# Layer-0 image key projection: one two-chunk job split into two wide-matmul jobs, with low halves assembled on the vector engine and job tables and pacing renumbered

A Trainium2 kernel in raw Bass, reviewed for correctness before it was run.

## The reference

~~~python
import numpy as np
import jax
import jax.numpy as jnp
def _softmax(x, axis=-1):
    return jax.nn.softmax(x, axis=axis)
def _gelu(x):
    return jax.nn.gelu(x, approximate=True)
def _silu(x):
    return jax.nn.silu(x)
def _sigmoid(x):
    return jax.nn.sigmoid(x)
def _layernorm(x, axis=-1, eps=1e-05):
    m = jnp.mean(x, axis=axis, keepdims=True)
    v = jnp.var(x, axis=axis, keepdims=True)
    return (x - m) / jnp.sqrt(v + eps)
def _scatter_add(tgt, idx, src, axis=0):
    return tgt.at[idx].add(src)
def _segment_sum(src, seg, n):
    return jax.ops.segment_sum(src, seg, n)
kernel_name = 'mk_xattn_seq_d2_seqx_r4_add196'
def setup_inputs(seed: int=0):
    np.random.seed(seed)
    _w = jnp.asarray
    def _rec_inputs():
        import jax
        import jax.numpy as jnp
        _rk = jax.random.key(seed)
        x = -0.0001108 + 0.9999 * jax.random.normal(jax.random.fold_in(_rk, 1), (8, 256, 320), jnp.float32)
        _lenS = 256 - jax.random.randint(jax.random.fold_in(_rk, 7), (8,), 0, max(1, 256 // 4) + 1, jnp.int32)
        _lenS2 = 256 - jax.random.randint(jax.random.fold_in(_rk, 8), (8,), 0, max(1, 256 // 4) + 1, jnp.int32)
        _ctx_2048P = jax.random.normal(jax.random.fold_in(_rk, 11), (8, 16, 512), jnp.float32)
        _ctx_2048c = jax.random.dirichlet(jax.random.fold_in(_rk, 511), 0.3 * jnp.ones((16,), jnp.float32), (8, 256))
        _ctx_2048t = jnp.einsum('bsk,bkd->bsd', _ctx_2048c, _ctx_2048P)
        _ctx_2048t = _ctx_2048t * jax.lax.rsqrt(jnp.mean(jnp.square(_ctx_2048t)) + 1e-12) * 0.953939
        ctx_2048 = -0.000395056 + 1.00006 * (_ctx_2048t + 0.3 * jax.random.normal(jax.random.fold_in(_rk, 611), (8, 256, 512), jnp.float32))
        fside_S_0 = jax.random.uniform(jax.random.fold_in(_rk, 12), (256,), jnp.float32, 0.0, 0.999706)
        return (x, ctx_2048, fside_S_0)
    x, ctx_2048, fside_S_0 = _rec_inputs()
    def _L0_xattn_setup():
        import jax, jax.numpy as jnp
        import numpy as np
        NUM_HEADS = 20
        TEXT_LEN = 77
        IP_SCALE = 1.0
        def _attend(q, k, v, sm_scale):
            scores = jnp.einsum('bhsd,bhld->bhsl', q, k) * sm_scale
            probs = jax.nn.softmax(scores, axis=-1)
            return jnp.einsum('bhsl,bhld->bhsd', probs, v)
        def _split_heads(x, h):
            b, s, c = x.shape
            return x.reshape(b, s, h, c // h).transpose(0, 2, 1, 3)
        def _merge_heads(x):
            b, h, s, d = x.shape
            return x.transpose(0, 2, 1, 3).reshape(b, s, h * d)
        key = jax.random.key(seed)
        ks = jax.random.split(key, 8)
        B, S, C, CC, L = (8, 1024, 320, 512, TEXT_LEN + 4)
        sd_q = 1.0 / np.sqrt(C)
        sd_kv = 1.0 / np.sqrt(CC)
        return {'hidden_states': jax.random.normal(ks[0], (B, S, C), jnp.float32), 'encoder_hidden_states': jax.random.normal(ks[1], (B, L, CC), jnp.float32), 'Wq': jax.random.normal(ks[2], (C, C), jnp.float32) * sd_q, 'Wk': jax.random.normal(ks[3], (C, CC), jnp.float32) * sd_kv, 'Wv': jax.random.normal(ks[4], (C, CC), jnp.float32) * sd_kv, 'Wk_ip': jax.random.normal(ks[5], (C, CC), jnp.float32) * sd_kv, 'Wv_ip': jax.random.normal(ks[6], (C, CC), jnp.float32) * sd_kv, 'Wo': jax.random.normal(ks[7], (C, C), jnp.float32) * sd_q, 'bo': jnp.zeros((C,), jnp.float32)}
    _L0_xattn_all = _L0_xattn_setup()
    _L0_xattn_in = {k: v for k, v in _L0_xattn_all.items() if k in ('Wq', 'Wk', 'Wv', 'Wk_ip', 'Wv_ip', 'Wo', 'bo')}
    del _L0_xattn_all
    def _L1_xattn_setup():
        import jax, jax.numpy as jnp
        import numpy as np
        HEADS = 20
        NUM_TOKENS = 4
        IP_SCALE = 1.0
        SEM_SCALE = 0.5
        RESCALE = 1.0
        EPS = 1e-12
        def _l2norm(x, axis=-1):
            n = jnp.sqrt(jnp.sum(x * x, axis=axis, keepdims=True))
            return x / jnp.maximum(n, EPS)
        key = jax.random.key(seed)
        ks = jax.random.split(key, 10)
        B, S, C = (2, 256, 320)
        T, E = (81, 512)
        inp = {'hidden_states': jax.random.normal(ks[0], (B, S, C), jnp.float32), 'encoder_hidden_states': jax.random.normal(ks[1], (B, T, E), jnp.float32), 'spatial_mask': jax.random.uniform(ks[2], (S,), jnp.float32), 'W_q': jax.random.normal(ks[3], (C, C), jnp.float32) * C ** (-0.5), 'W_k': jax.random.normal(ks[4], (E, C), jnp.float32) * E ** (-0.5), 'W_v': jax.random.normal(ks[5], (E, C), jnp.float32) * E ** (-0.5), 'W_k_ip': jax.random.normal(ks[6], (E, C), jnp.float32) * E ** (-0.5), 'W_v_ip': jax.random.normal(ks[7], (E, C), jnp.float32) * E ** (-0.5), 'W_out': jax.random.normal(ks[8], (C, C), jnp.float32) * C ** (-0.5), 'b_out': jnp.zeros((C,), jnp.float32)}
        return inp
    _L1_xattn_all = _L1_xattn_setup()
    _L1_xattn_in = {k: v for k, v in _L1_xattn_all.items() if k in ('W_q', 'W_k', 'W_v', 'W_k_ip', 'W_v_ip', 'W_out', 'b_out')}
    del _L1_xattn_all
    return {'x': x, 'ctx_2048': ctx_2048, 'fside_S_0': fside_S_0, 'L0_xattn_Wq': _L0_xattn_in['Wq'], 'L0_xattn_Wk': _L0_xattn_in['Wk'], 'L0_xattn_Wv': _L0_xattn_in['Wv'], 'L0_xattn_Wk_ip': _L0_xattn_in['Wk_ip'], 'L0_xattn_Wv_ip': _L0_xattn_in['Wv_ip'], 'L0_xattn_Wo': _L0_xattn_in['Wo'], 'L0_xattn_bo': _L0_xattn_in['bo'], 'L1_xattn_W_q': _L1_xattn_in['W_q'], 'L1_xattn_W_k': _L1_xattn_in['W_k'], 'L1_xattn_W_v': _L1_xattn_in['W_v'], 'L1_xattn_W_k_ip': _L1_xattn_in['W_k_ip'], 'L1_xattn_W_v_ip': _L1_xattn_in['W_v_ip'], 'L1_xattn_W_out': _L1_xattn_in['W_out'], 'L1_xattn_b_out': _L1_xattn_in['b_out']}
def reference(x, ctx_2048, fside_S_0, L0_xattn_Wq, L0_xattn_Wk, L0_xattn_Wv, L0_xattn_Wk_ip, L0_xattn_Wv_ip, L0_xattn_Wo, L0_xattn_bo, L1_xattn_W_q, L1_xattn_W_k, L1_xattn_W_v, L1_xattn_W_k_ip, L1_xattn_W_v_ip, L1_xattn_W_out, L1_xattn_b_out):
    import jax
    import jax.numpy as jnp
    def _L0_xattn_ref(hidden_states, encoder_hidden_states, Wq, Wk, Wv, Wk_ip, Wv_ip, Wo, bo):
        import jax, jax.numpy as jnp
        import numpy as np
        NUM_HEADS = 20
        TEXT_LEN = 77
        IP_SCALE = 1.0
        def _attend(q, k, v, sm_scale):
            scores = jnp.einsum('bhsd,bhld->bhsl', q, k) * sm_scale
            probs = jax.nn.softmax(scores, axis=-1)
            return jnp.einsum('bhsl,bhld->bhsd', probs, v)
        def _split_heads(x, h):
            b, s, c = x.shape
            return x.reshape(b, s, h, c // h).transpose(0, 2, 1, 3)
        def _merge_heads(x):
            b, h, s, d = x.shape
            return x.transpose(0, 2, 1, 3).reshape(b, s, h * d)
        residual = hidden_states
        B, S, C = hidden_states.shape
        H = NUM_HEADS
        D = C // H
        sm_scale = 1.0 / jnp.sqrt(jnp.asarray(D, hidden_states.dtype))
        text = encoder_hidden_states[:, :TEXT_LEN, :]
        ip = encoder_hidden_states[:, TEXT_LEN:, :]
        q = _split_heads(hidden_states @ Wq.T, H)
        k = _split_heads(text @ Wk.T, H)
        v = _split_heads(text @ Wv.T, H)
        out_text = _merge_heads(_attend(q, k, v, sm_scale))
        k_ip = _split_heads(ip @ Wk_ip.T, H)
        v_ip = _split_heads(ip @ Wv_ip.T, H)
        out_ip = _merge_heads(_attend(q, k_ip, v_ip, sm_scale))
        out = out_text + IP_SCALE * out_ip
        out = out @ Wo.T + bo
        return out + residual
    def _L1_xattn_ref(hidden_states, encoder_hidden_states, spatial_mask, W_q, W_k, W_v, W_k_ip, W_v_ip, W_out, b_out):
        import jax, jax.numpy as jnp
        import numpy as np
        HEADS = 20
        NUM_TOKENS = 4
        IP_SCALE = 1.0
        SEM_SCALE = 0.5
        RESCALE = 1.0
        EPS = 1e-12
        def _l2norm(x, axis=-1):
            n = jnp.sqrt(jnp.sum(x * x, axis=axis, keepdims=True))
            return x / jnp.maximum(n, EPS)
        B, S, C = hidden_states.shape
        H = HEADS
        Dh = C // H
        attn_scale = Dh ** (-0.5)
        residual = hidden_states
        text_ehs = encoder_hidden_states[:, :-NUM_TOKENS]
        ip_ehs = encoder_hidden_states[:, -NUM_TOKENS:]
        def heads(x):
            return x.reshape(B, -1, H, Dh).transpose(0, 2, 1, 3)
        q = heads(hidden_states @ W_q)
        k_t = heads(text_ehs @ W_k)
        v_t = heads(text_ehs @ W_v)
        scores_t = jnp.einsum('bhsd,bhtd->bhst', q, k_t) * attn_scale
        probs_t = jax.nn.softmax(scores_t, axis=-1)
        text_out = jnp.einsum('bhst,bhtd->bhsd', probs_t, v_t)
        text_out = text_out.transpose(0, 2, 1, 3).reshape(B, S, C)
        k_ip = heads(ip_ehs @ W_k_ip)
        v_ip = heads(ip_ehs @ W_v_ip)
        attn_scores = jnp.einsum('bhsd,bhnd->bhsn', q, k_ip) * attn_scale
        qsem = jnp.einsum('bhst,bte->bhse', probs_t, text_ehs)
        qsem = _l2norm(qsem)
        ip_n = _l2norm(ip_ehs)
        sem = jnp.einsum('bhse,bne->bhsn', qsem, ip_n)
        sem = jax.lax.stop_gradient(sem)
        fused = attn_scores + SEM_SCALE * sem
        probs_ip = jax.nn.softmax(fused, axis=-1)
        probs_ip = probs_ip * spatial_mask[None, None, :, None]
        ip_out = jnp.einsum('bhsn,bhnd->bhsd', probs_ip, v_ip)
        ip_out = ip_out.transpose(0, 2, 1, 3).reshape(B, S, C)
        out = text_out + IP_SCALE * ip_out
        out = out @ W_out + b_out
        out = out + residual
        return out / RESCALE
    x = _L0_xattn_ref(x, ctx_2048, L0_xattn_Wq, L0_xattn_Wk, L0_xattn_Wv, L0_xattn_Wk_ip, L0_xattn_Wv_ip, L0_xattn_Wo, L0_xattn_bo)
    x = _L1_xattn_ref(x, ctx_2048, fside_S_0, L1_xattn_W_q, L1_xattn_W_k, L1_xattn_W_v, L1_xattn_W_k_ip, L1_xattn_W_v_ip, L1_xattn_W_out, L1_xattn_b_out)
    return x
_drawn_inputs = setup_inputs
def setup_inputs(seed=0):
    import zlib
    import numpy as np
    out = dict(_drawn_inputs(seed))
    spreads = {'L0_xattn_bo': (0.0, 0.1), 'L1_xattn_b_out': (0.0, 0.1)}
    factors = {}
    for name, (base, spread) in spreads.items():
        noise = np.random.default_rng([zlib.crc32(name.encode()), seed]).standard_normal(out[name].shape)
        drawn = base * np.exp(spread * noise) if base else spread * noise
        out[name] = jnp.asarray(drawn.astype(out[name].dtype))
    for name, factor in factors.items():
        out[name] = (out[name] * factor).astype(out[name].dtype)
    return out
~~~

## The kernel before

This version passed the check below.

Parts that the change does not touch are left out, as marked.

~~~python
from contextlib import ExitStack
import numpy as np
import concourse.bass as bass
from concourse import mybir
F32 = mybir.dt.float32
F32R = mybir.dt.float32r
ALU = mybir.AluOpType
ACT = mybir.ActivationFunctionType
AX = mybir.AxisListType.X
B, S, C, E, H, D = 8, 256, 320, 512, 20, 16
U = 2 * B
TXT0 = 77
TXT1 = 252
NIP = 4
KEPT = 2
KC = 3
EC = 4
NG = 5
NP = H // 2
KROWS = 48
QROWS = 52
IROWS = 16
PR = 3
HR = 2
VS = 22
VW = H * VS + 10
CHUNK = (128, 128, 64)
PARTS = ((0, 1), (2,))
HALVES = (slice(0, 2), slice(2, 4))
JOBS = (("Qa", "Qb", "Kt", "Ka", "Kb", "KT", "V0", "V1", "V2"),
        ("Qa", "Qb", "Ka", "Kb", "V1", "V2", "G0", "G1"))
LOWS = (("Qa", "Qb", "Ka", "Kb", "KT"), ("Qa", "Qb", "Ka", "Kb", "G0", "G1"))
SIZE = {"Qa": 16, "Qb": 5, "Kt": 12, "KT": 3, "Ka": 24, "Kb": 8, "V0": 12, "V1": 12, "V2": 12, "G0": 4, "G1": 8}
PACE = ((13, 13, 12, 12, 11, 10, 10, 9, 8, 6), (12, 11, 11, 11, 10, 9, 9, 6, 5, 5))
FIRST = (14, 14, 14, 14, 9, 3, 2, 2, 2, 30)
LATE_MAX = ((0, 0), (1, 0))
PAIRS = (2, 1, 2, 1, 2, 1, 1, 0, 0, 0)
PAIRS_FIRST = (2, 1, 2, 1, 1, 1, 1, 1, 0, 0)
SHIFT = 7
IP_AT = ((1, 0), (1, 2))
def lay(u):
    return u // B
def job_no(u, job):
    before = 9 * u if u <= B else 9 * B + 8 * (u - B)
    return before + JOBS[lay(u)].index(job) + 1
def low_no(u, job):
    before = 5 * u if u <= B else 5 * B + 6 * (u - B)
    return before + LOWS[lay(u)].index(job) + 1
def norm_parts(u):
    return {g: (4 * g, 4 * g + 4) for g in range(NG)} if u == U - 1 else {3: (0, 16), 4: (16, H)}
def norms_no(u, g):
    return 2 * (u - B) + list(norm_parts(u)).index(g) + 1
def folded(u):
    return B <= u < U - 2
def closing_no(u):
    return u - (U - 2) + 1
def thirds(n):
    return n // 3, n // 3, n - 2 * (n // 3)
def plan(u, j):
    L, q = lay(u) if u >= 0 else 0, u * NP + j
    pace = () if u + 2 >= U else FIRST if u < 0 else PACE[lay(u + 2)]
    pieces = []
    if pace:
        before = sum(pace[:j])
        for n in thirds(pace[j]):
            ends = 0
            done = []
            for job in JOBS[lay(u + 2)]:
                ends += SIZE[job]
                if before < ends <= before + n:
                    done.append(job)
            before += n
            pieces.append([("bg", n)] + [("done", u + 2, job) for job in done])
    else:
        pieces = [[], [], []]
    many = PAIRS_FIRST if u < 0 else PAIRS
    pairs = [("max", u + 1, jj) for jj in range(sum(many[:j]), sum(many[:j + 1]))] if u + 1 < U else []
# ... lines 78 to 137 left out
    return out
def high_columns(m):
    return slice(128 * m, 128 * m + CHUNK[m])
def low_columns(m):
    return slice(C, C + 64) if m == 2 else slice(C + 64 + 128 * m, C + 192 + 128 * m)
LOW_PIECES = ((slice(0, 256), slice(C + 64, 2 * C)), (slice(256, C), slice(C, C + 64)))
# ... lines 144 to 150 left out
def build(nc, xT, cT, cipT, fs, Wq0, Wk0, Wv0, Wki0, Wvi0, Wo0, bo0,
          Wq1, Wk1, Wv1, Wki1, Wvi1, Wo1, bo1, ident_d, ind_d, hm_d, outT):
    with ExitStack() as ctx:
        def sb(name, shape, dt=F32):
            return ctx.enter_context(nc.sbuf_tensor(name, shape, dt))
        def ps(name):
            return ctx.enter_context(nc.psum_tensor(name, [128, 512], F32))
        def sem(name):
            return ctx.enter_context(nc.semaphore(name))
# ... lines 160 to 175 left out
        QP = [sb(f"QP{i}", [128, NP, 2, S], F32R) for i in range(2)]
        KP = [sb(f"KP{i}", [128, NP, S], F32R) for i in range(2)]
# ... lines 178 to 182 left out
        VX = [VX_all[:, VW * i:VW * i + VW] for i in range(3)]
        TI = VX_all[:, 0:4 * C].rearrange("p (r c n) -> p r c n", r=2, c=2)
        VY = [sb(f"VY{i}", [128, 2, VW]) for i in range(3)]
        VXh = [v[:, 0:H * VS].rearrange("p (h r) -> p h r", r=VS) for v in VX]
        VYh = [v[:, :, 0:H * VS].rearrange("p c (h r) -> p c h r", r=VS) for v in VY]
        P = sb("P", [128, PR, 2, 2, S])
        Y = sb("Y", [128, PR, 2, 2, S])
# ... lines 190 to 195 left out
        G = [flat(wkv)[:, 896 * i:896 * i + 896] for i in range(3)]
        PH = [flat(wkv)[:, 2688 + 1024 * i:2688 + 1024 * i + 1024].rearrange("p (c a s) -> p c a s", c=2, a=2) for i in range(HR)]
        Vs = [sb(f"Vs{i}", [128, 512]) for i in range(2)]
        O2 = sb("O2", [128, 2, 2, C])
        O = [O2[:, i] for i in range(2)]
# ... lines 201 to 209 left out
        ST = sb("ST", [128, 2, H, 6])
# ... lines 211 to 220 left out
        VB = VB_all[:, :].rearrange("p (n c) -> p n c", c=C)
# ... lines 222 to 247 left out
        qd = [[nc.dram_tensor(f"q{p}d{u}", shape, F32, kind="Internal").ap()
               for p, shape in enumerate(((2, 3, 128, S), (1, 3, 64, S)))] for u in range(U)]
        kd = [[nc.dram_tensor(f"k{p}d{u}", shape, F32, kind="Internal").ap()
               for p, shape in enumerate(((2, 3, 128, S), (1, 3, 64, S)))] for u in range(U)]
        cd = [nc.dram_tensor(f"cd{b}", (128, EC * 2 * S), F32, kind="Internal").ap() for b in range(B)]
        vipd = nc.dram_tensor("vipd", (B, NIP * C), F32, kind="Internal").ap()
        x1d = nc.dram_tensor("x1d", (C, B * S), F32, kind="Internal").ap()
# ... lines 255 to 282 left out
        def split_context(u):
            return u < B + KEPT
        def context_ready(u):
            return (lo_c, 4 * (u + 1)) if split_context(u) else (l_cc, 16 * (u - B - KEPT + 1))
        held = {}
# ... lines 288 to 291 left out
        def tensor_program(_):
# ... lines 293 to 296 left out
            def freed(what):
# ... lines 298 to 300 left out
                elif kind == "bg":
                    pe.wait_ge(ac_bg, job_no(a, what[2]))
                    if what[2] in LOWS[lay(a)]:
                        pe.wait_ge(dv_bg, low_no(a, what[2]))
                    if lay(a) and what[2] in ("V1", "V2"):
                        pe.wait_ge(dv_vg, 2 * (a - B) + 1 + (what[2] == "V2"))
                elif kind == "sc":
                    pe.wait_ge(ac_exp, 2 * a + what[2] + 1)
# ... lines 309 to 326 left out
                elif kind == "ip":
                    pe.wait_ge(*((ac_ip, 1), (ac_ip, 2), (dv_ip, 1), (dv_ip, 2), (dv_ip, 2), (ac_ip, 5))[a])
            def take(*what):
                bank = min((b for b in pool if id(b) not in held), key=lambda b: at.get(id(b), 0))
                if id(bank) in left:
# ... lines 332 to 335 left out
                return bank
            def give(bank, behind=0):
                clock[0] += 1
                at[id(bank)] = clock[0] + behind
# ... lines 340 to 363 left out
            def stacked512(W, ts):
                out = []
                for k in range(EC):
                    pair = [(both(W, k), chi[:, k, ts]), (W[:, k, high_columns(2)], clo[:, k, ts])]
                    out += pair if k < EC - 1 else pair[::-1]
                return out
            def keys512(W, m, ts):
                hs, ls = high_columns(m), low_columns(m)
                out = []
                for k in range(EC):
                    out += [(W[:, k, hs], chi[:, k, ts]), (W[:, k, hs], clo[:, k, ts]), (W[:, k, ls], chi[:, k, ts])]
                return out
            def pairs512(W, ms, ts):
                out = []
                for k in range(EC):
                    out += [(W[:, 0, k, ms], chi[:, k, ts]), (W[:, 0, k, ms], clo[:, k, ts]), (W[:, 1, k, ms], chi[:, k, ts])]
                return out
            def gram(bank, ch):
                ts, wide = slice(128 * ch, 128 * ch + 128), 384 + 128 * ch
                steps = []
                for k in range(EC):
                    whole = [(slice(0, wide), chi[:, k, ts], cc[:, k, :, :].rearrange("p z s -> p (z s)")[:, 0:wide])]
                    cross = [(slice(S, S + 128), clo[:, k, ts], chi[:, k, 0:128])] if ch else []
                    steps += whole + cross if k == 0 else cross + whole
                for n, (cols, l, r) in enumerate(steps):
                    made = mm(bank[:, cols], l, r, start=(n == 0), stop=(n == len(steps) - 1))
                    if n == len(steps) - 1:
                        made.then_inc(pe_bg, 1)
                        give(bank)
                    yield
            def prepare(u):
                L = lay(u)
                for part, chunks in enumerate(PARTS):
                    bank = take("bg", u, "Qa" if part == 0 else "Qb")
                    pe.wait_ge(lo_w[f"q{L}"], 1)
                    pe.wait_ge(lo_x, 3 * (u + 1))
                    if part == 1:
                        yield from chain(bank[:, 0:S], stacked320(wq, khi, klo), pe_bg, bank)
                    else:
                        for n, m in enumerate(chunks):
                            yield from chain(bank[:, n * S:n * S + S], pairs320(wq, m, khi, klo),
                                             *((pe_bg, bank) if m == chunks[-1] else ()))
                if L == 0:
                    bank = take("bg", u, "Kt")
                    pe.wait_ge(lo_w["k0"], 1)
                    pe.wait_ge(*context_ready(u))
                    for n, _ in enumerate(chain(bank[:, 0:C], [(c, w) for w, c in pairs512(wk, slice(0, C), slice(0, 128))], pe_bg, bank)):
                        yield
                        if n == 5:
                            pe.wait_ge(lo_w["k0"], 2)
                for part, chunks in enumerate(PARTS):
                    bank = take("bg", u, "Ka" if part == 0 else "Kb")
                    pe.wait_ge(*((lo_w["k1"], 2) if L else (lo_w["ki0"], 2)))
                    pe.wait_ge(*context_ready(u))
                    lo = 0 if L else TXT0 - 1
                    if part == 1:
                        yield from chain(bank[:, lo:S], stacked512(wki, slice(lo, S)), pe_bg, bank)
                    else:
                        for n, m in enumerate(chunks):
                            yield from chain(bank[:, n * S + lo:n * S + S], keys512(wki, m, slice(lo, S)),
                                             *((pe_bg, bank) if m == chunks[-1] else ()))
                if L == 0:
                    bank = take("bg", u, "KT")
                    pe.wait_ge(ac_bg, job_no(u, "Kt"))
                    pe.wait_ge(l_w["ident"], 16)
                    for m in range(KC):
                        made = nc.tensor.transpose(bank[0:CHUNK[m], 78 * m:78 * m + TXT0],
                                                   kt[0:TXT0, 128 * m:128 * m + CHUNK[m]], ident[0:TXT0, 0:TXT0])
                        if m == KC - 1:
                            made.then_inc(pe_bg, 1)
                            give(bank)
                        yield
                for job, ch, w in (("V0", 0, wv), ("V1", 0, wvi), ("V2", 1, wvi))[L:]:
                    bank = take("bg", u, job)
                    if L:
                        pe.wait_ge(lo_w["v1"], 2)
                        pe.wait_ge(dv_ic, u - B + 1)
                    else:
                        pe.wait_ge(lo_w["v0" if job == "V0" else "vi0"], 1)
                    ts = slice(128 * ch, 128 * ch + 128)
                    n = C + NIP * L
# ... lines 445 to 462 left out
            def shift_rows(u):
                R = 2 * H if lay(u) == 0 else H
# ... lines 465 to 492 left out
            def quad(q, dst):
# ... lines 494 to 497 left out
                pe.wait_ge(ac_ph, 2 * k + 2)
                pe.wait_ge(ac_bg, job_no(u, "G1"))
                pe.wait_ge(dv_bg, low_no(u, "G1"))
                jobs = ((0, 0), (512, 0), (256, 1), (640, 1)) if dst == 0 else ((128, 0), (384, 1), (768, 1))
                for n, (col, src) in enumerate(jobs):
# ... lines 503 to 505 left out
            def weigh(u, g):
                L, i = lay(u), u % 3
                last = u * NP + 2 * g + 1
                pe.wait_ge(ac_exp, 2 * last + 2)
                pe.wait_ge(ac_bg, job_no(u, "V2"))
                pe.wait_ge(dv_set, 2)
                if L == 0:
# ... lines 513 to 568 left out
            def output(u, part):
                L = lay(u)
                bank = take("op", u, part)
                pe.wait_ge(lo_w[f"o{L}"], 1)
                pe.wait_ge(ac_ot, 2 * u + 2)
                pe.wait_ge(dv_ot, 2 * u + 2)
# ... lines 575 to 582 left out
                for n, m in enumerate(PARTS[part]):
                    M = CHUNK[m]
# ... lines 585 to 598 left out
            def last_image(u):
                pe.wait_ge(ac_wt, closing_no(u))
                pe.wait_ge(ac_mb, closing_no(u))
                for m in range(KC):
                    mm(bank_of["op", u, m][0:CHUNK[m], 0:S], Mb[:, m * 128:m * 128 + CHUNK[m]], wT[:, :],
                       start=False, stop=True).then_inc(pe_op, 1)
            def image_values(u):
                bank = take("mb", u)
                pe.wait_ge(dv_bd, closing_no(u))
                pe.wait_ge(lo_w["o1"], 1)
                out = bank[0:H * NIP, 0:C]
                for k in range(KC):
# ... lines 611 to 617 left out
            def image_tokens(part):
                if part == 0:
# ... lines 620 to 629 left out
                    pe.wait_ge(dv_set, 3)
                    mm(bank[:, 0:128], ones, cs[:, 128:256], start=True, stop=True).then_inc(pe_ip, 1)
                    give(bank)
                else:
                    pe.wait_ge(dv_set, 4)
                    for i in range(2):
                        bank = take("ip", 3 + i)
                        pe.wait_ge(ac_ip, i + 1)
                        for m in range(KC):
                            M = CHUNK[m]
# ... lines 640 to 642 left out
                    bank = take("ip", 5)
                    mm(bank[0:B * NIP, 0:C], stack, parts[1], start=True, stop=True).then_inc(pe_ip, 1)
                    give(bank)
            def repeat(n):
# ... lines 647 to 698 left out
        def store(engine, dma, u, job, part, planes, dram, signal):
            for tile, zs, lows in planes:
                engine.wait_ge(ac_bg, job_no(u, job))
                if lows:
                    engine.wait_ge(dv_bg, low_no(u, job))
                if part == 0:
                    for z in range(3)[zs]:
# ... lines 706 to 726 left out
        def load_keys(engine, dma, u, m):
            i, js = u % 2, slice(4 * m, min(4 * m + 4, NP))
            engine.wait_ge(l_k, 80 * (u + 1))
            if u >= 2:
                engine.wait_ge(pe_sc, 2 * ((u - 2) * NP + js.stop))
# ... lines 732 to 746 left out
        def scalar_program(_):
            ac = Once(nc.scalar)
            act = nc.scalar.activation
            def copy(out, src):
                return act(out, src, ACT.Copy)
            def split_x(u):
                ac.wait_ge(l_x, 32 * (u + 1))
                ac.wait_ge(l_k, 80 * u)
                if u:
                    ac.wait_ge(pe_bg, job_no(u - 1, "Qb"))
                for k in range(KC):
                    copy(khi[0:CHUNK[k], k, :], xin[0:CHUNK[k], k, :]).then_inc(ac_x, 1)
            def split_c(u):
                ac.wait_ge(l_c, 16 * (u + 1))
                if u:
                    ac.wait_ge(pe_bg, job_no(u - 1, JOBS[lay(u - 1)][-1]))
                ac.wait_ge(l_cs, 16 * (min(u, B) - KEPT))
                for k in range(EC):
                    copy(chi[:, k, :], c_sb[:, k, :]).then_inc(ac_c, 1)
            def split_w(W, src, landed, ks=slice(None)):
                ac.wait_ge(*landed)
                copy(W[:, ks, 0:C] if W in (wq, wo, wki) else W[:, 0, ks, 0:C], src).then_inc(ac_w, 1)
            def projection(u, job):
                L, b, i = lay(u), u % B, u % 3
                bank = projected(u, job)
                ac.wait_ge(pe_bg, job_no(u, job))
                if job[0] == "Q":
                    M, cs, n = job_parts(job)
                    ac.wait_ge(l_q, 80 * u)
                    copy(qhi[0:M, cs, :], two(bank, M, n)).then_inc(ac_bg, 1)
                elif job == "Kt":
                    if u:
                        ac.wait_ge(pe_bg, job_no(u - 1, "KT"))
                    copy(kt[0:TXT0, :], bank[0:TXT0, 0:C]).then_inc(ac_bg, 1)
                elif job == "KT":
                    ac.wait_ge(l_k, 80 * u)
                    copy(khi[:, 0:2, 0:TXT0], bank[:, 0:156].rearrange("p (c t) -> p c t", c=2)[:, :, 0:TXT0])
                    copy(khi[0:64, 2, 0:TXT0], bank[0:64, 156:156 + TXT0]).then_inc(ac_bg, 1)
                elif job[0] == "K":
                    M, cs, n = job_parts(job)
                    src = two(bank, M, n)
                    ac.wait_ge(l_k, 80 * u)
                    if L == 0:
                        copy(khi[0:M, cs, TXT0:S], src[:, :, TXT0:S]).then_inc(ac_bg, 1)
                    else:
                        ac.wait_ge(dv_ip, 2)
                        copy(khi[0:M, cs, TXT1:S], kip[0:M, 0, cs, NIP * b:NIP * b + NIP].bitcast(F32))
                        copy(klo[0:M, cs, TXT1:S], kip[0:M, 1, cs, NIP * b:NIP * b + NIP].bitcast(F32))
                        copy(khi[0:M, cs, 0:TXT1], src[:, :, 0:TXT1]).then_inc(ac_bg, 1)
                elif job[0] == "V":
                    src = bank[:, 0:C].rearrange("p (h d) -> p h d", d=D)
                    ac.wait_ge(dv_set, 2)
                    ac.wait_ge(pe_pv, NG * (u - 2))
                    if job == "V0":
                        copy(VXh[i][0:TXT0, :, 0:D], src[0:TXT0]).then_inc(ac_bg, 1)
                    elif job == "V1" and L == 0:
                        copy(VYh[i][64:128, 0, :, 0:D], src[64:128]).then_inc(ac_bg, 1)
                    else:
                        copy(VYh[i][:, int(job[1]) - 1, :, 0:D], src).then_inc(ac_bg, 1)
                else:
                    ch = int(job[1])
                    ac.wait_ge(pe_gp, 2 * NP * (u - B - 2))
                    ac.wait_ge(pe_bg, job_no(B - 1, "V2"))
                    copy(G[i][:, 256 * ch:256 * ch + 256], bank[:, 0:S]).then_inc(ac_bg, 1)
            def shift_rows(u):
                R = 2 * H if lay(u) == 0 else H
                ac.wait_ge(pe_sr, u + 1)
                if u:
                    ac.wait_ge(*rows_landed(u - 1))
                copy(mhi[0:R, :], bank_of["sr", u][0:R, 0:S]).then_inc(ac_sr, 1)
                if u < B:
                    rows_out(ac, nc.scalar.dma_start, u, (mhi,))
# ... lines 819 to 822 left out
            def rounded_weights(q, halves):
                k = q - B * NP
                for n in range(2):
                    ac.wait_ge(pe_sc, 2 * q + n + 1)
                    ac.wait_ge(pe_gp, 2 * (k - HR) + 2)
                    ac.wait_ge(po_y, 2 * (k - HR) + 2)
                    ac.wait_ge(pe_bg, job_no(B - 1, "V2"))
                    act(split(PH[q % HR], n, halves), scored(q, n), ACT.Exp, scale=0.25).then_inc(ac_ph, 1)
            def weights(q, halves):
                twice = {"bias": ln2[:, 0:1]} if q >= B * NP else {}
                for n in range(2):
                    ac.wait_ge(pe_sc, 2 * q + n + 1)
                    ac.wait_ge(pe_pv, (q - PR) // 2 + 1)
                    ac.wait_ge(lo_w["ki0"], 2)
                    ac.wait_ge(lo_w["v0"], 1)
                    ac.wait_ge(dv_set, 1)
                    act(split(P[:, q % PR], n, halves), scored(q, n), ACT.Exp, scale=0.25, **twice).then_inc(ac_exp, 1)
            def evacuate(u, g):
# ... lines 841 to 843 left out
                ac.wait_ge(pe_nt, n - 1)
                copy(Vs[n % 2][:, 0:w], pPV[:, 0:w]).then_inc(ac_vs, 1)
            def attention_back(u, part):
                bank = bank_of["ot", u, part]
                ac.wait_ge(pe_ot, 2 * u + part + 1)
                ac.wait_ge(pe_op, 2 * u)
                if part == 0:
                    copy(ahi[:, 0:2, :], two(bank, 128, 2)).then_inc(ac_ot, 1)
                else:
                    copy(ahi[0:64, 2, :], bank[0:64, 0:S]).then_inc(ac_ot, 1)
            def image_weights(u):
                ac.wait_ge(dv_f, 2 * (u - B) + 2)
                act(ex[:, :, :, :], t1[:, :, :, :], ACT.Exp, scale=0.25).then_inc(ac_ex, 1)
            def image_tokens(part):
                if part == 0:
                    for i in range(2):
                        ac.wait_ge(pe_ip, i + 1)
                        copy(parts[i], bank_of["ip", i][:, 0:C]).then_inc(ac_ip, 1)
                else:
                    ac.wait_ge(pe_ip, 4)
                    bank = bank_of["ip", 3]
                    copy(kip[:, 0, 0:2, :], bank[:, 0:64].rearrange("p (c n) -> p c n", n=32))
                    copy(kip[0:64, 0, 2, :], bank[0:64, 64:96]).then_inc(ac_ip, 1)
                    ac.wait_ge(pe_ip, 5)
                    bank = bank_of["ip", 4]
                    copy(vhi[:, 0:2, :], bank[:, 0:64].rearrange("p (c n) -> p c n", n=32))
                    copy(vhi[0:64, 2, :], bank[0:64, 64:96]).then_inc(ac_ip, 1)
                    ac.wait_ge(pe_ip, 6)
                    copy(vip, bank_of["ip", 5][0:B * NIP, 0:C]).then_inc(ac_ip, 1)
            def image_weights_back(u):
                ac.wait_ge(pe_wt, closing_no(u))
                ac.wait_ge(pe_op, 2 * u)
                ac.wait_ge(po_mix, U - 2 - B)
                copy(wT, bank_of["wt", u][0:H * NIP, 0:S]).then_inc(ac_wt, 1)
            def image_values(u):
                ac.wait_ge(pe_mb, closing_no(u))
                ac.wait_ge(pe_op, 2 * u)
                ac.wait_ge(po_mix, U - 2 - B)
                copy(Mb, bank_of["mb", u][0:H * NIP, 0:C]).then_inc(ac_mb, 1)
            split_x(0)
            split_w(wq, sq0, (l_w["q0"], 48))
# ... lines 885 to 898 left out
            for l in range(2):
                copy(ind[:, l, :], ind_f[l]).then_inc(ac_set, 1)
            for u in range(-1, U):
                for j in range(NP):
# ... lines 903 to 947 left out
        def vector_program(_):
            dv = Once(nc.vector)
            tt, stt = nc.vector.tensor_tensor, nc.vector.scalar_tensor_tensor
            SUB, MUL, ADD = ALU.subtract, ALU.mult, ALU.add
            own = [0]
            def low(out, src, hi):
                return tt(out, src, hi.bitcast(F32), SUB)
            def then(made):
                made.then_inc(dv_q, 1)
                own[0] += 1
            def settled():
                dv.wait_ge(dv_q, own[0])
            def split_x(u):
                ks = (2,) if 0 < u <= B + 2 else range(KC)
                for k in ks:
                    K = CHUNK[k]
                    dv.wait_ge(ac_x, 3 * u + k + 1)
                    dst = klo[:, k, :] if k < 2 else khi[64:128, 2, :]
                    low(dst, xin[0:K, k, :], khi[0:K, k, :]).then_inc(lo_x, 1)
            def split_c(u):
                for k in range(EC):
                    dv.wait_ge(ac_c, 4 * u + k + 1)
                    low(clo[:, k, :], c_sb[:, k, :], chi[:, k, :]).then_inc(lo_c, 1)
            def split_w(W, src, name, number, ks=slice(None)):
                dv.wait_ge(ac_w, number)
                if name[0] == "q":
                    for cs, ls in LOW_PIECES:
                        low(W[:, 0:2, ls], src[:, 0:2, cs], W[:, 0:2, cs])
                        made = low(W[0:64, 2, ls], src[0:64, 2, cs], W[0:64, 2, cs])
                    made.then_inc(lo_w[name], 1)
                elif name == "ki0":
                    for cs, ls in LOW_PIECES:
                        made = low(W[:, ks, ls], src[:, :, cs], W[:, ks, cs])
                    made.then_inc(lo_w[name], 1)
                else:
                    low(W[:, 1, ks, 0:C], src, W[:, 0, ks, 0:C]).then_inc(lo_w[name], 1)
            def stacked_low(u, job, out, bank, hi, cols):
                if u:
                    dv.wait_ge(dv_bg, low_no(u, job) - 1)
                dv.wait_ge(ac_bg, job_no(u, job))
                then(low(gap[0:64, cols], bank[0:64, cols], hi))
                settled()
                tt(out, gap[0:64, cols], bank[64:128, cols], ADD).then_inc(dv_bg, 1)
            def projection(u, job):
                L, b, i = lay(u), u % B, u % 3
                bank = projected(u, job)
                if job in ("Qb", "Kb"):
                    cols = slice(0, S) if job == "Qb" else slice(0, TXT1) if L else slice(TXT0, S)
                    lo, hi = (qlo, qhi) if job == "Qb" else (klo, khi)
                    stacked_low(u, job, lo[0:64, 2, cols], bank, hi[0:64, 2, cols], cols)
                    return
                if job in LOWS[L]:
                    dv.wait_ge(ac_bg, job_no(u, job))
                if job[0] == "Q":
                    M, cs, n = job_parts(job)
                    low(qlo[0:M, cs, :], two(bank, M, n), qhi[0:M, cs, :]).then_inc(dv_bg, 1)
                elif job == "KT":
                    low(klo[:, 0:2, 0:TXT0], bank[:, 0:156].rearrange("p (c t) -> p c t", c=2)[:, :, 0:TXT0], khi[:, 0:2, 0:TXT0])
                    low(klo[0:64, 2, 0:TXT0], bank[0:64, 156:156 + TXT0], khi[0:64, 2, 0:TXT0]).then_inc(dv_bg, 1)
                elif job in ("Ka", "Kb"):
                    M, cs, n = job_parts(job)
                    src = two(bank, M, n)
                    if L == 0:
                        low(klo[0:M, cs, TXT0:S], src[:, :, TXT0:S], khi[0:M, cs, TXT0:S]).then_inc(dv_bg, 1)
                    else:
                        low(klo[0:M, cs, 0:TXT1], src[:, :, 0:TXT1], khi[0:M, cs, 0:TXT1]).then_inc(dv_bg, 1)
                elif job == "V1" and L == 0:
                    dv.wait_ge(ac_bg, job_no(u, job))
                    nc.vector.memset(VYh[i][64:TXT0, 0, :, 0:D], 0.0).then_inc(dv_fix, 1)
                elif job[0] == "V" and L:
                    ch = int(job[1]) - 1
                    dv.wait_ge(ac_bg, job_no(u, job))
                    dv.wait_ge(pe_pv, NG * (u - 2))
                    dv.wait_ge(po_ip, 1)
                    copied = tt(VYh[i][:, ch, :, 16:20], bank[:, None, C:C + NIP].to_broadcast([128, H, NIP]),
                                invip[:, None, NIP * b:NIP * b + NIP].to_broadcast([128, H, NIP]), MUL)
                    if u < B + 3:
# ... lines 1025 to 1029 left out
                elif job[0] == "G":
# ... lines 1031 to 1033 left out
                    lo = G[i][:, 512 + 128 * ch:512 + 128 * ch + n]
                    dv.wait_ge(dv_bg, low_no(u, job) - 1)
                    then(low(gap[:, 0:n], bank[:, 0:n], hi[:, 0:n]))
                    settled()
                    if ch == 0:
                        stt(lo, bank[:, S:S + 128], 2.0, gap[:, 0:128], MUL, ADD).then_inc(dv_bg, 1)
                    else:
                        stt(lo[:, 128:256], bank[:, S + 128:S + 256], 2.0, gap[:, 128:256], MUL, ADD)
                        then(tt(gap[:, 0:128], gap[:, 0:128], bank[:, S:S + 128], ADD))
                        settled()
                        nc.vector.tensor_scalar(lo[:, 0:128], gap[:, 0:128], 2.0, None, MUL).then_inc(dv_bg, 1)
            def image_columns(u):
                if split_context(u):
                    dv.wait_ge(ac_c, 4 * u + 4)
                dv.wait_ge(*context_ready(u))
                dv.wait_ge(pe_bg, job_no(u - 1, "V2"))
                nc.vector.tensor_copy(wvi[:, 0, :, C:C + NIP], chi[:, :, TXT1:S].bitcast(F32))
                nc.vector.tensor_copy(wvi[:, 1, :, C:C + NIP], clo[:, :, TXT1:S].bitcast(F32)).then_inc(dv_ic, 1)
            def maximum(u, h):
# ... lines 1053 to 1056 left out
                if u < B:
                    nc.vector.tensor_reduce(m_sb[:, :, h], v[:, :, 0:TXT0], AX, ALU.max)
                    nc.vector.tensor_reduce(m_sb[:, :, H + h], v[:, :, TXT0:S], AX, ALU.max).then_inc(dv_mx, 1)
                else:
                    nc.vector.tensor_reduce(m_sb[:, :, h], v[:, :, 0:TXT1], AX, ALU.max)
                    dv.wait_ge(dv_f, 2 * (u - 3 - B) + 1)
                    nc.vector.tensor_copy(ipS[u % 3][:, :, h, :], v[:, :, TXT1:S]).then_inc(dv_mx, 1)
            def shift_rows(u):
                R = 2 * H if lay(u) == 0 else H
                dv.wait_ge(ac_sr, u + 1)
                if u:
                    dv.wait_ge(*rows_landed(u - 1))
                low(mlo[0:R, :], bank_of["sr", u][0:R, 0:S], mhi[0:R, :]).then_inc(dv_sr, 1)
            def quad(q, dst):
                k, p = q - B * NP, q % PR
# ... lines 1072 to 1075 left out
            def normalize(u, g):
# ... lines 1077 to 1081 left out
                dv.wait_ge(pe_nt, n + 1)
                dv.wait_ge(lo_w["vi0"], 1)
                if u >= 2:
                    dv.wait_ge(pe_ot, 2 * (u - 1))
# ... lines 1086 to 1088 left out
                if L == 0:
# ... lines 1090 to 1092 left out
                    dv.wait_ge(dv_nb, n + 1)
                    tt(od, ta[:, :, :], tb[:, :, :], ADD).then_inc(dv_o, 1)
                else:
                    rb = rs[:, 0:2, :, None].to_broadcast([128, 2, 4, D])
# ... lines 1097 to 1105 left out
            def image_softmax(u):
# ... lines 1107 to 1110 left out
                dv.wait_ge(dv_st, k + 1)
                tt(t1[:, :, :, :], t1[:, :, :, :], ipS[u % 3][:, :, :, :], ADD).then_inc(dv_f, 1)
                dv.wait_ge(dv_f, 2 * k + 1)
                then(nc.vector.tensor_reduce(mx[:, :, :], t1[:, :, :, :], AX, ALU.max))
# ... lines 1115 to 1130 left out
            def image_add(u):
                od = O[u % 2][:, :, :]
                dv.wait_ge(dv_o, (u + 1) * NG)
                dv.wait_ge(po_mix, u - B + 1)
                tt(od, od, TI[:, 0], ADD).then_inc(dv_add, 1)
            def attention_back(u, part):
                bank = bank_of["ot", u, part]
                dv.wait_ge(ac_ot, 2 * u + part + 1)
                if part == 0:
                    low(alo[:, :, :], two(bank, 128, 2), ahi[:, 0:2, :]).then_inc(dv_ot, 1)
                else:
                    low(ahi[64:128, 2, :], bank[0:64, 0:S], ahi[0:64, 2, :]).then_inc(dv_ot, 1)
            def output(u, part):
                L, b = lay(u), u % B
# ... lines 1145 to 1148 left out
                for n, m in enumerate(PARTS[part]):
                    M = CHUNK[m]
# ... lines 1151 to 1157 left out
            def last_output(u):
                dv.wait_ge(l_r[u % 2], 32 * (u // 2 + 1))
                for m in range(KC):
                    M = CHUNK[m]
                    dst = xres[0:M, u % 2, m, :]
                    dv.wait_ge(pe_op, 2 * u + m + 1)
                    nc.vector.scalar_tensor_tensor(dst, bank_of["op", u, m][0:M, 0:S], bo[1][0:M, m:m + 1], dst,
                                                   ADD, ADD).then_inc(dv_op, 1)
            def image_sums():
                dv.wait_ge(l_w["const"], 16 * 6)
                dv.wait_ge(l_w["ident"], 16)
                tt(csq[:, :, :], cip[:, :, :], cip[:, :, :], MUL).then_inc(dv_set, 1)
                nc.vector.tensor_reduce(stack, ident[:, :].rearrange("p (k n) -> p n k", n=B * NIP), AX, ADD).then_inc(dv_set, 1)
            def image_tokens(part):
                if part == 0:
# ... lines 1173 to 1176 left out
                else:
# ... lines 1178 to 1183 left out
                    low(vlo[:, 0:2, :], bank[:, 0:64].rearrange("p (c n) -> p c n", n=32), vhi[:, 0:2, :])
                    low(vlo[0:64, 2, :], bank[0:64, 64:96], vhi[0:64, 2, :]).then_inc(dv_ip, 1)
            def image_values(u):
                b = u % B
# ... lines 1188 to 1196 left out
                for v, dst in ((vhi, bdh), (vlo, bdl)):
                    for k in range(KC):
                        K = CHUNK[k]
# ... lines 1200 to 1270 left out
        def gpsimd_program(_):
            po = Once(nc.gpsimd)
            tt = nc.gpsimd.tensor_tensor
            SUB, ADD, MUL, POW = ALU.subtract, ALU.add, ALU.mult, ALU.pow
            def split_x(u):
                for k in range(2):
                    po.wait_ge(ac_x, 3 * u + k + 1)
                    tt(klo[:, k, :], xin[:, k, :], khi[:, k, :].bitcast(F32), SUB).then_inc(lo_x, 1)
            def split_c(u):
                for k in range(EC):
                    po.wait_ge(ac_c, 4 * u + k + 1)
                    tt(clo[:, k, :], c_sb[:, k, :], chi[:, k, :].bitcast(F32), SUB).then_inc(lo_c, 1)
            def split_w(W, src, name, number, ks=slice(None)):
                po.wait_ge(ac_w, number)
                if name == "k1":
                    for cs, ls in LOW_PIECES:
                        made = tt(W[:, ks, ls], src[:, :, cs], W[:, ks, cs].bitcast(F32), SUB)
                    made.then_inc(lo_w[name], 1)
                elif name[0] in "qo":
                    for cs, ls in LOW_PIECES:
                        tt(W[:, 0:2, ls], src[:, 0:2, cs], W[:, 0:2, cs].bitcast(F32), SUB)
                        made = tt(W[0:64, 2, ls], src[0:64, 2, cs], W[0:64, 2, cs].bitcast(F32), SUB)
                    made.then_inc(lo_w[name], 1)
                else:
                    tt(W[:, 1, ks, 0:C], src, W[:, 0, ks, 0:C].bitcast(F32), SUB).then_inc(lo_w[name], 1)
            def weights(q, halves):
                k, p = q - B * NP, q % PR
                for ch in range(2):
                    po.wait_ge(ac_exp, 2 * q + (2 if halves else ch + 1))
                    po.wait_ge(ac_ph, 2 * k + (2 if halves else ch + 1))
                    po.wait_ge(pe_pv, (q - PR) // 2 + 1)
                    po.wait_ge(lo_w["k1"], 2)
                    po.wait_ge(lo_w["v1"], 2)
                    y, w, r = (t.rearrange("p a s -> p (a s)") for t in (Y[:, p, ch, :, :], P[:, p, ch, :, :], PH[q % HR][:, ch, :, :]))
# ... lines 1305 to 1543 left out
def kernel(**inputs):
# ... lines 1545 to 1549 left out
    T = lambda a: _np.ascontiguousarray(a.T)
# ... lines 1551 to 1565 left out
    P = lambda a: _np.ascontiguousarray(a[:, order])
# ... lines 1567 to 1582 left out
    for name, a in arrays.items():
        a = _np.ascontiguousarray(a)
        feeds[f"in_{name}"] = a
        args.append(nc.dram_tensor(f"in_{name}", a.shape, _mybir.dt.from_np(a.dtype), kind="ExternalInput").ap())
    args.append(nc.dram_tensor("out_T", (C, B * S), _mybir.dt.float32, kind="ExternalOutput").ap())
# ... lines 1588 to 1592 left out
~~~

## The change

The layer-0 job `Ka` needed 24 matmuls, because each of its two output chunks multiplied high weights by `chi` and by `clo` in separate passes. The change makes one job per chunk, `K0` and `K1`. In each, one wide matmul streams both context planes of `cc` against the high weights, and a second adds low weights times `chi`, giving 8 matmuls per chunk. The scalar engine rounds the first half into `khi`; the vector engine subtracts it into `gap` and adds the second half into `klo`. `JOBS`, `LOWS`, `SIZE`, `PACE`, `FIRST`, `job_no` and `low_no` are renumbered to match.

~~~diff
--- before.py
+++ after.py
@@ -26,26 +26,26 @@
 VW = H * VS + 10
 CHUNK = (128, 128, 64)
 PARTS = ((0, 1), (2,))
 HALVES = (slice(0, 2), slice(2, 4))
-JOBS = (("Qa", "Qb", "Kt", "Ka", "Kb", "KT", "V0", "V1", "V2"),
+JOBS = (("Qa", "Qb", "Kt", "K0", "K1", "Kb", "KT", "V0", "V1", "V2"),
         ("Qa", "Qb", "Ka", "Kb", "V1", "V2", "G0", "G1"))
-LOWS = (("Qa", "Qb", "Ka", "Kb", "KT"), ("Qa", "Qb", "Ka", "Kb", "G0", "G1"))
-SIZE = {"Qa": 16, "Qb": 5, "Kt": 12, "KT": 3, "Ka": 24, "Kb": 8, "V0": 12, "V1": 12, "V2": 12, "G0": 4, "G1": 8}
-PACE = ((13, 13, 12, 12, 11, 10, 10, 9, 8, 6), (12, 11, 11, 11, 10, 9, 9, 6, 5, 5))
-FIRST = (14, 14, 14, 14, 9, 3, 2, 2, 2, 30)
+LOWS = (("Qa", "Qb", "K0", "K1", "Kb", "KT"), ("Qa", "Qb", "Ka", "Kb", "G0", "G1"))
+SIZE = {"Qa": 16, "Qb": 5, "Kt": 12, "KT": 3, "Ka": 24, "K0": 8, "K1": 8, "Kb": 8, "V0": 12, "V1": 12, "V2": 12, "G0": 4, "G1": 8}
+PACE = ((12, 12, 11, 11, 10, 9, 9, 9, 7, 6), (12, 11, 11, 11, 10, 9, 9, 6, 5, 5))
+FIRST = (14, 14, 14, 14, 2, 2, 2, 2, 2, 30)
 LATE_MAX = ((0, 0), (1, 0))
 PAIRS = (2, 1, 2, 1, 2, 1, 1, 0, 0, 0)
 PAIRS_FIRST = (2, 1, 2, 1, 1, 1, 1, 1, 0, 0)
 SHIFT = 7
 IP_AT = ((1, 0), (1, 2))
 def lay(u):
     return u // B
 def job_no(u, job):
-    before = 9 * u if u <= B else 9 * B + 8 * (u - B)
+    before = 10 * u if u <= B else 10 * B + 8 * (u - B)
     return before + JOBS[lay(u)].index(job) + 1
 def low_no(u, job):
-    before = 5 * u if u <= B else 5 * B + 6 * (u - B)
+    before = 6 * u
     return before + LOWS[lay(u)].index(job) + 1
 def norm_parts(u):
     return {g: (4 * g, 4 * g + 4) for g in range(NG)} if u == U - 1 else {3: (0, 16), 4: (16, H)}
 def norms_no(u, g):
@@ -390,8 +390,19 @@
                     if n == len(steps) - 1:
                         made.then_inc(pe_bg, 1)
                         give(bank)
                     yield
+            def wide_keys(bank, m):
+                n = S - TXT0 + 1
+                for k in range(EC):
+                    mm(bank[:, 0:2 * n].rearrange("p (z t) -> p z t", z=2), wki[:, k, high_columns(m)], cc[:, k, :, TXT0 - 1:S],
+                       start=(k == 0), stop=False)
+                    yield
+                    made = mm(bank[:, 0:n], wki[:, k, low_columns(m)], chi[:, k, TXT0 - 1:S], start=False, stop=(k == EC - 1))
+                    if k == EC - 1:
+                        made.then_inc(pe_bg, 1)
+                        give(bank)
+                    yield
             def prepare(u):
                 L = lay(u)
                 for part, chunks in enumerate(PARTS):
                     bank = take("bg", u, "Qa" if part == 0 else "Qb")
@@ -410,9 +421,14 @@
                     for n, _ in enumerate(chain(bank[:, 0:C], [(c, w) for w, c in pairs512(wk, slice(0, C), slice(0, 128))], pe_bg, bank)):
                         yield
                         if n == 5:
                             pe.wait_ge(lo_w["k0"], 2)
-                for part, chunks in enumerate(PARTS):
+                for m in range(2 - 2 * L):
+                    bank = take("bg", u, f"K{m}")
+                    pe.wait_ge(lo_w["ki0"], 2)
+                    pe.wait_ge(*context_ready(u))
+                    yield from wide_keys(bank, m)
+                for part, chunks in list(enumerate(PARTS))[1 - L:]:
                     bank = take("bg", u, "Ka" if part == 0 else "Kb")
                     pe.wait_ge(*((lo_w["k1"], 2) if L else (lo_w["ki0"], 2)))
                     pe.wait_ge(*context_ready(u))
                     lo = 0 if L else TXT0 - 1
@@ -781,8 +797,11 @@
                 elif job == "KT":
                     ac.wait_ge(l_k, 80 * u)
                     copy(khi[:, 0:2, 0:TXT0], bank[:, 0:156].rearrange("p (c t) -> p c t", c=2)[:, :, 0:TXT0])
                     copy(khi[0:64, 2, 0:TXT0], bank[0:64, 156:156 + TXT0]).then_inc(ac_bg, 1)
+                elif job in ("K0", "K1"):
+                    ac.wait_ge(l_k, 80 * u)
+                    copy(khi[:, int(job[1]), TXT0:S], bank[:, 1:S - TXT0 + 1]).then_inc(ac_bg, 1)
                 elif job[0] == "K":
                     M, cs, n = job_parts(job)
                     src = two(bank, M, n)
                     ac.wait_ge(l_k, 80 * u)
@@ -990,8 +1009,17 @@
                 tt(out, gap[0:64, cols], bank[64:128, cols], ADD).then_inc(dv_bg, 1)
             def projection(u, job):
                 L, b, i = lay(u), u % B, u % 3
                 bank = projected(u, job)
+                if job in ("K0", "K1"):
+                    m, n = int(job[1]), S - TXT0 + 1
+                    if u:
+                        dv.wait_ge(dv_bg, low_no(u, job) - 1)
+                    dv.wait_ge(ac_bg, job_no(u, job))
+                    then(low(gap[:, TXT0:S], bank[:, 1:n], khi[:, m, TXT0:S]))
+                    settled()
+                    tt(klo[:, m, TXT0:S], gap[:, TXT0:S], bank[:, n + 1:2 * n], ADD).then_inc(dv_bg, 1)
+                    return
                 if job in ("Qb", "Kb"):
                     cols = slice(0, S) if job == "Qb" else slice(0, TXT1) if L else slice(TXT0, S)
                     lo, hi = (qlo, qhi) if job == "Qb" else (klo, khi)
                     stacked_low(u, job, lo[0:64, 2, cols], bank, hi[0:64, 2, cols], cols)
~~~

## The check

The check is the build for the chip, then a run in the instruction-level simulator with its race detector on. The run must end, and the outputs must be finite and agree with the reference within bounds. The ways it can end:

A. it passes
B. a data race: two accesses to the same memory (SBUF, PSUM or DRAM) that nothing orders, a PSUM bank conflict among them
C. a semaphore race: a wait that different increments can meet, or an increment or clear that is not ordered with a wait and can change what the wait sees
D. deadlock or hang: instructions wait on each other for ever, whether the build finds the cycle, the simulator stops, or the run times out
E. NaN or inf turns up in an output or on the way
F. wrong values: finite, but they differ from the reference by more than the check allows
G. a read of memory that was never written or still holds another tile's data, or an access out of bounds
H. the build refuses the kernel: no space, an operand or instruction that the hardware rules do not allow, or a check of the builder such as low-precision accumulation
I. the chip stops the program with an error

## The review, before the run

**Counts.** Layer 0 now has 10 jobs and 6 lows; layer 1 keeps 8 and 6. So `10 * u`, `10 * B + 8 * (u - B)` and `6 * u` are right. `wide_keys` yields 2·EC = 8 times, matching `SIZE`. The layer-0 total is 16+5+12+8+8+8+3+36 = 96. `PACE[0]` and `FIRST` both sum to 96. `Kb` and `KT` still end in the same `j` as before (57 and 60; j = 5 in `PACE`, j = 4 and 5 in `FIRST`). `prepare` runs Kt, K0, K1, Kb, KT in `JOBS` order, and `list(enumerate(PARTS))[1 - L:]` leaves layer 1 alone.

**Shapes.** n = 256−77+1 = 180. The wide output is 2×180 = 360 fp32 columns, inside one bank. The scalar copy reads columns 1:180, which is 179 wide and equals `TXT0:S`. The vector engine reads 1:180 and 181:360, also 179 each. Each vector instruction has one PSUM input. G jobs already use `gap` on all 128 partitions.

**Numerics.** Columns 0:n hold Wh·ch + Wl·ch and columns n:2n hold Wh·cl. The result (bank0 − hi) + bank1 contains the same three products as before. `stacked_low` already splits this way.

**PSUM bits.** The first matmul has `start=True` and covers all 360 columns; later ones accumulate. The last matmul has `stop=True` but covers only `bank[:, 0:n]`, so no matmul with `stop=True` writes columns n:2n. `stacked512` reverses its last pair and `gram` ends on `whole`, so older code always closed on the full region. The Trainium skill's PSUM page says the last-matmul flag has no observable effect on hardware. A stricter simulator check remains possible.

**khi, klo, cc.** The scalar write follows `pe_bg` for the job, hence after Qb's reads, and `l_k, 80 * u` covers the previous stores. The vector write to `klo` follows `ac_bg`. PE keeps `lo_w["ki0"], 2` and `context_ready(u)`. Banks are freed on `ac_bg` and `dv_bg`, because K0 and K1 are in `LOWS[0]`. The scalar and vector reads of one bank are ordered by `ac_bg`.

**gap: the least trusted place.** `gap` is one buffer, now used by Qb, K0, K1 and Kb in every layer-0 unit. Each use writes it with `low`, settles on `dv_q`, then reads it in an add that increments `dv_bg`. The next user may overwrite it only after that add.

For u ≥ 1, `dv.wait_ge(dv_bg, low_no(u, job) - 1)` gives this order. K1 of u = 1 waits for low_no(1, K1) − 1 = 9, which is K0's add.

The wait stands under `if u:`, so u = 0 has none. There K0's add reads `gap[:, 77:256]` and K1's `low` writes the same bytes. Between them K1 waits only for `ac_bg, job_no(0, "K1")` = 5. That comes from the scalar copy, which waits for PE. PE waits for `ki0`, the context and a bank no longer in use, and none of these depends on K0's add. `settled()` in K0 covers only its first instruction, and K1's `settled()` comes after the write. Kb has the same gap after K1, through `stacked_low`.

Only queue order remains. The kernel does not rely on that elsewhere: G1 waits for G0's `dv_bg`, and `maximum` waits on `dv_f` before rewriting `ipS`, which the same engine read three units earlier. Previously the only unguarded pair at u = 0 was Qb then Kb. Ka's job stood between them, and start-up waits such as `ki0` (with a vector-engine path) may have ordered them. K0 to K1 has no such job between. If the detector accepts a same-engine read followed by a write, this is harmless.

**Deadlock.** One more bank is taken per layer-0 unit, the selection stays least recently used, and consumers run in the same order. No cycle is visible.

**Left-out code.** A remaining layer-0 lookup of `"Ka"` would stop the build. Key stores should hang on `KT`, the last writer of `khi`.

Chances: A 0.38, B 0.43, C 0.02, D 0.03, E 0.01, F 0.03, G 0.04, H 0.05, I 0.01.

Forecast: B

## The result

The version failed with a data race.

~~~text
RaceCondition: Single-core race (core 0)
WRITE(gap) without proper synchronization with prior op READ(gap) which is DVE instruction #40, but this WRITE is only synchronized with DVE instructions through #39.
Prior Instruction I-8637 : DVE TensorTensor wait:S[dv_q]>=6 out=[dt.float32r@klo_set+77:[[768, 128], [1, 179]]] in=[dt.float32@gap_set+77:[[256, 128], [1, 179]], dt.float32@pB3_set+181:[[512, 128], [1, 179]]] op=AluOpType.add  update:S[dv_bg]++1
Current Instruction I-8639 : DVE TensorTensor wait:S[ac_bg]>=5 out=[dt.float32@gap_set+77:[[256, 128], [1, 179]]] in=[dt.float32@pB4_set+1:[[512, 128], [1, 179]], dt.float32@khi_set+333:[[768, 128], [1, 179]]] op=AluOpType.subtract  update:S[dv_q]++1
~~~

## The repair

A later version passed the same check. Against the failing version:

~~~diff
--- before.py
+++ after.py
@@ -995,31 +995,29 @@
                         made = low(W[0:64, 2, ls], src[0:64, 2, cs], W[0:64, 2, cs])
                     made.then_inc(lo_w[name], 1)
                 elif name == "ki0":
                     for cs, ls in LOW_PIECES:
                         made = low(W[:, ks, ls], src[:, :, cs], W[:, ks, cs])
                     made.then_inc(lo_w[name], 1)
                 else:
                     low(W[:, 1, ks, 0:C], src, W[:, 0, ks, 0:C]).then_inc(lo_w[name], 1)
             def stacked_low(u, job, out, bank, hi, cols):
-                if u:
-                    dv.wait_ge(dv_bg, low_no(u, job) - 1)
+                dv.wait_ge(dv_bg, low_no(u, job) - 1)
                 dv.wait_ge(ac_bg, job_no(u, job))
                 then(low(gap[0:64, cols], bank[0:64, cols], hi))
                 settled()
                 tt(out, gap[0:64, cols], bank[64:128, cols], ADD).then_inc(dv_bg, 1)
             def projection(u, job):
                 L, b, i = lay(u), u % B, u % 3
                 bank = projected(u, job)
                 if job in ("K0", "K1"):
                     m, n = int(job[1]), S - TXT0 + 1
-                    if u:
-                        dv.wait_ge(dv_bg, low_no(u, job) - 1)
+                    dv.wait_ge(dv_bg, low_no(u, job) - 1)
                     dv.wait_ge(ac_bg, job_no(u, job))
                     then(low(gap[:, TXT0:S], bank[:, 1:n], khi[:, m, TXT0:S]))
                     settled()
                     tt(klo[:, m, TXT0:S], gap[:, TXT0:S], bank[:, n + 1:2 * n], ADD).then_inc(dv_bg, 1)
                     return
                 if job in ("Qb", "Kb"):
                     cols = slice(0, S) if job == "Qb" else slice(0, TXT1) if L else slice(TXT0, S)
                     lo, hi = (qlo, qhi) if job == "Qb" else (klo, khi)
                     stacked_low(u, job, lo[0:64, 2, cols], bank, hi[0:64, 2, cols], cols)
~~~

## Which parts matter

Each of these was run through the same check:

- only the part of the repair at lines 1004 to 1005 (from `if u:`) of the failing version: failed with a data race, as before
- only the part of the repair at lines 1015 to 1016 (from `if u:`) of the failing version: failed with a data race, as before

## Why

The fault is the guard `if u:` in front of `dv.wait_ge(dv_bg, low_no(u, job) - 1)`. It stands in two places: the new `K0`/`K1` branch of the vector engine's `projection`, and `stacked_low`, which serves `Qb` and `Kb`. `gap` is a single buffer. Each layer-0 job that uses it writes it with `low`, waits on `dv_q`, and then reads it in an add that increments `dv_bg`. The next job may write `gap` again only after that add. The `dv_bg` wait states this order, but it is skipped for u = 0.

The message can be placed by counting. `JOBS[0]` begins Qa, Qb, Kt, K0, K1, so `job_no(0, "K1")` is 5. The failing write carries `wait:S[ac_bg]>=5`, so it belongs to `K1` of u = 0. Its input `khi_set+333` is 256 + 77, chunk 1 from `TXT0`. The prior instruction writes `klo_set+77`, chunk 0, and reads `gap_set+77` with 179 columns. It is the add of `K0`.

The failing write names only the `ac_bg` wait. That value comes from the scalar engine's copy for `K1`, which waits for the matmuls of `K1`. Neither follows from the add of `K0`. The message says the write is synchronized through DVE instruction #39, while the read is #40. This fits `settled()`: in `K0` it orders the add behind `K0`'s own `low`, and nothing ahead of the `low` of `K1` waits for the add. The `settled()` in `K1` comes after the offending write.

The repair drops the guard in both places. With `low_no(0, …)` equal to 1 to 6 for Qa, Qb, K0, K1, Kb, KT, the waits in u = 0 become 1 for `Qb`, 2 for `K0`, 3 for `K1` and 4 for `Kb`. A count of 3 is reached only by the add of `K0`, and 4 only by the add of `K1`, since the vector engine makes these increments in order. Each wait is met by an instruction earlier in the same queue, so no cycle arises. The added waits order the accesses themselves; they do not merely hide them.

The runs of parts show that both places are needed:
- With only the `stacked_low` part, `K0` to `K1` is still unguarded, which is the reported pair.
- With only the `K0`/`K1` part, `Kb` of u = 0 still enters `stacked_low` with no `dv_bg` wait and writes `gap[0:64, 77:256]`, which the add of `K1` reads. That run failed with a data race. Its message is not printed, so naming this pair is a reading of the code.

The waits gained by `Qb` and `K0` in u = 0 are not shown to be necessary. No earlier job of u = 0 uses `gap` before `Qb`. The pair `Qb` to `K0` was not the one reported, and what orders it, if anything, depends on lines left out. The repair touches nothing else, and the repaired version passed. So the renumbering, the pacing, the 360-column matmul and the closing matmul over only `bank[:, 0:n]` did not fail this check.

The version before the change passed with the same guard in `stacked_low`. In its printed code only `Qb` and then `Kb` used `gap` in u = 0, with the two-chunk `Ka` job between. The change put two further users next to each other and copied the guard. Why the older pair passed is not settled.

## On a chip

Harm on a chip is not shown. The Trainium skill's VectorE page warns that consecutive vector instructions without a wait can overlap and measures stale reads for read-after-write, but this is a write after a read on the same engine, for which that page gives no measurement. The missing order rests on the code and the tool message.

## The review in hindsight

The forecast was right, and the deciding step was the right one: "The wait stands under `if u:`, so u = 0 has none." The review then named the two instructions, the bytes `gap[:, 77:256]` and the only remaining wait, `ac_bg` 5. The tool printed the same things. It also checked that `settled()` in `K0` covers only the first instruction and that the one in `K1` comes too late.

Its further remark, "Kb has the same gap after K1, through `stacked_low`," is supported by the run that repaired only the `K0`/`K1` branch and still raced.

The point it left open was whether the detector accepts a same-engine read followed by a write. It weighed this by precedent: G1 waits for `dv_bg` of G0, and `maximum` waits on `dv_f` before rewriting `ipS`. Precedent in the kernel suggests what the detector demands but does not prove it; the run settled the question for this pair.

## What to carry to other kernels

When a change adds users of a shared scratch buffer, list every consecutive pair of users in the first trip as well as the steady state. A wait under `if u:` gives no order within trip 0, so where an earlier user exists in trip 0 something else must order the pair, and such a guard must be checked again when users are added. Queue order on one engine did not satisfy this race detector for a read followed by a write: at every function that writes the buffer, check that an explicit drain of that engine stands between the earlier read and the write, or that some wait ahead of the write can be met only after the earlier read has completed, such as a wait on the reader's own increment.
